# A change to a kernel

A Trainium2 kernel in Tile. Each change is traced through the code before it is run; then its result is given, and at the end why.

## The inputs

From the reference program:

~~~python
kernel_name = 'mk_adj_resnorm_d2_adj_512_ea45e1'
~~~

The reference program's inputs, by name, type and shape:

~~~text
x: float32 [3327, 512]
adj: float32 [3327, 3327]
L0_gnn_W: float32 [4, 512, 128]
L0_gnn_b: float32 [4, 128]
L0_gnn_a_self: float32 [4, 128]
L0_gnn_a_neigh: float32 [4, 128]
L1_gnn_W_sa: float32 [512, 512]
L1_gnn_a_sa: float32 [1, 1024]
L1_gnn_W_gcnb: float32 [512, 512]
L1_gnn_b_gcnb: float32 [512]
L1_gnn_Wa: float32 [1, 1024]
L1_gnn_ba: float32 [1]
L1_gnn_Wb: float32 [1, 1024]
L1_gnn_bb: float32 [1]
~~~

## The kernel

This version passes the check below. Parts that the changes do not touch are left out, as marked.

~~~python
from contextlib import ExitStack
import concourse.bass as bass
import concourse.tile as tile
from concourse import mybir
from concourse.masks import make_identity
from concourse._compat import with_exitstack
F32 = mybir.dt.float32
AF = mybir.ActivationFunctionType
ALU = mybir.AluOpType
AX = mybir.AxisListType
PSUM = bass.MemoryType.PSUM
P = 128
LN_EPS = 1e-5
I32 = mybir.dt.int32
BF16 = mybir.dt.bfloat16
BIG = 1e30
NEG = 1e10
NG = (12, 14)
S = 24
CAPS = (14, 12, 11, 10, 9, 9, 8, 8, 7, 6, 6, 5) + (14, 13, 11, 10, 10, 9, 9, 8, 8, 7, 7, 6, 5, 4)
STAIRS = (50, 30, 18, 11, 7, 5, 3, 2, 1, 1)
LW = 32
ND = 25
LEVELS = 4
U = 6
GB = 7
AT = 12
NCOL = 8
GRP = 4
CH = 512
def halves_of(nt):
    return [
        [m0 + 4 * c + s for s in range(4) for c in range(4) if m0 + 4 * c + s < m1] for m0, m1 in ((0, 16), (16, nt))
    ]
def pairs_of(nt):
    ms = sum(halves_of(nt), [])
    return list(zip(ms[::2], ms[1::2]))
def row_bcast(src, n, offset=0):
    return bass.AP(tensor=src.tensor, offset=src.offset + offset, ap=[[0, P], [1, n]])
def load_rows(nc, dst, src, rows):
    cut = rows - rows % 16
    if cut:
        nc.sync.dma_start(dst[:cut], src[:cut])
    if cut < rows:
        nc.sync.dma_start(dst[cut:rows], src[cut:rows])
def top8(nc, pool, dst, src, width, tag, i):
    for r in range(S // 8):
        nc.vector.max(dst[:, 8 * r : 8 * r + 8], src)
        if 8 * (r + 1) < S:
            rest = pool.tile([P, width], F32, tag=f"top{tag}", name=f"top{tag}{i}_{r}", bufs=2)
            nc.vector.match_replace(rest, dst[:, 8 * r : 8 * r + 8], src, 0.0)
            src = rest
# ... lines 53 to 77 left out
):
    nc = tc.nc
    N, F = out.shape
    NP = x.shape[0]
    H, FO = a_self.shape
    KT = F // P
    NT = NP // P
    assert len(CAPS) == NT == sum(NG) and NP == N + 1
    HC = F // 2 + H
    ROW = F + 2 * H
    chunks = list(range(0, NP, CH))
    T0 = (0, NG[0])
    B = len(STAIRS)
# ... lines 91 to 93 left out
    const = ctx.enter_context(tc.tile_pool(name="const", bufs=1))
    dram = ctx.enter_context(tc.tile_pool(name="dram", bufs=1, space=bass.MemoryType.DRAM))
    table0 = dram.tile([NP, ROW], F32, name="table0")
    table1 = dram.tile([NP, ROW], F32, name="table1")
    own1 = dram.tile([NG[1] * P, 2, ROW], F32, name="own1")
    lists0 = dram.tile([NG[0] * P, LW], I32, name="lists0")
    def scatter(group, dst, rows, src, last=None):
        put = nc.gpsimd.indirect_dma_start(
            out=dst, out_offset=bass.IndirectOffsetOnAxis(ap=rows, axis=0), in_=src, in_offset=None,
            bounds_check=last, oob_is_err=last is None,
        ).ins
        tc.declare_no_dep(put, group=group, reason="their rows are disjoint")
        tc.add_to_no_dep_group(group, put)
        nc.gpsimd.nop(nofuse=True)
    x1a = ctx.enter_context(tc.tile_pool(name="x1a", bufs=1))
    x1 = [x1a.tile([P, NG[0], ROW], F32, name="x1a"), None]
    srt = [const.tile([P, n, LW], I32, name=f"srt{i}") for i, n in enumerate(NG)]
    ident = const.tile([P, P], F32, name="ident")
    ones = const.tile([P, P], F32, name="ones")
    bias0 = const.tile([P, F], F32, name="bias0")
    bias_g = const.tile([P, F], F32, name="bias_g")
    bias8 = const.tile([P, NCOL], F32, name="bias8")
    ovf = const.tile([P, NT, 3], F32, name="ovf")
    v1 = const.tile([P, KT, NCOL], F32, name="v1")
    v1sum = const.tile([P, NCOL], F32, name="v1sum")
    selves = const.tile([P, NT], F32, name="selves")
    to_row = const.tile([P, P], F32, name="to_row")
    to_node = const.tile([P, P], F32, name="to_node")
    step_of = const.tile([P, B], F32, name="step_of")
    no_step = const.tile([P, B], F32, name="no_step")
    ids2 = [const.tile([P, 1], I32, name=f"ids2_{g}") for g in range(2)]
    es2 = [const.tile([P, H], F32, name=f"es2_{g}") for g in range(2)]
    def place(j):
        return (0, j) if j < NG[0] else (1, j - NG[0])
    def own(j):
        g, i = place(j)
        return srt[g][:, i, 0:1]
    def row1(j):
        g, i = place(j)
        return x1[g][:, i, :]
    def slots(j):
        return S + 1 if j in T0 else CAPS[j] + 1
    ls = ctx.enter_context(tc.tile_pool(name="ls", bufs=1, side="right"))
    p0 = tc.alloc_tile_pool(name="p0", bufs=1, side="right")
    psl = tc.alloc_tile_pool(name="psl", bufs=1, space=PSUM, side="right")
    pj = tc.alloc_tile_pool(name="pj", bufs=1, side="left")
    psf = tc.alloc_tile_pool(name="psf", bufs=2, space=PSUM, side="left")
    w0 = pj.tile([P, KT, 2, HC], F32, name="w0")
    nc.sync.dma_start(w0, W0)
    a_rows = []
    for s, a in enumerate((a_neigh, a_self)):
        a_row = pj.tile([P, F], F32, name=f"a_row{s}")
        nc.scalar.dma_start(a_row, row_bcast(a, F))
        a_rows.append(a_row)
    xcs = {}
    def load_x(i):
        if i < len(chunks):
            cw = min(CH, NP - chunks[i])
            xc = xcs[i] = pj.tile([P, KT, CH], F32, tag="xc", name=f"xc{i}", bufs=3)
            nc.sync.dma_start(xc[:, :, :cw], xB[i] if cw == CH else xL)
    halves = halves_of(NT)
    loaded = {}
    def load_adj(i):
        cw = min(CH, NP - chunks[i])
        for q, (a, b) in enumerate(pairs_of(NT)):
            at = p0.tile([P, 2, CH], F32, tag="at", name=f"at{i}_{a}", bufs=AT)
            nc.sync.dma_start(at[:, :, :cw], adjB[i, q] if cw == CH else adjL[q])
            ones_of = at.bitcast(BF16).rearrange("p t (n w) -> p t n w", w=2)[:, :, :cw, 1]
            loaded[i, a], loaded[i, b] = ones_of[:, 0], ones_of[:, 1]
    load_x(0)
    wsa0 = pj.tile([P, KT, F], F32, name="wsa0")
    nc.scalar.dma_start(wsa0, W_sa.rearrange("(k p) o -> p k o", p=P))
    asa_rows = []
    for s in range(2):
        a_row = pj.tile([P, F], F32, name=f"asa_row{s}")
        nc.scalar.dma_start(a_row, row_bcast(a_sa, F, s * F))
        asa_rows.append(a_row)
    load_x(1)
    for i in range(len(chunks)):
        load_adj(i)
        load_x(i + 2)
    nc.vector.memset(ones, 1.0)
    make_identity(nc, ident)
    pow2 = p0.tile([P, 4, 32], BF16, name="pow2")
    nc.gpsimd.memset(pow2, 0.0)
    pq = p0.tile([P, 8], I32, name="pq")
    nc.gpsimd.iota(pq, pattern=[[-16, 8]], base=0, channel_multiplier=1)
    inside = p0.tile([P, 8], F32, name="inside")
    nc.vector.tensor_scalar(inside, pq, 0, None, ALU.is_ge)
    upto = p0.tile([P, 8], F32, name="upto")
    nc.vector.tensor_scalar(upto, pq, 15, None, ALU.is_le)
    nc.vector.tensor_mul(inside, inside, upto)
    nc.vector.tensor_scalar(inside, inside, 256.0, None, ALU.mult)
    nc.vector.tensor_scalar(pq, pq, 127, None, ALU.add)
    nc.vector.tensor_scalar(pq, pq, 23, None, ALU.logical_shift_left)
    for s in range(4):
        nc.vector.tensor_mul(pow2[:, s, 8 * s : 8 * s + 8], inside, pq.bitcast(F32))
    less1 = p0.tile([P, P], BF16, name="less1")
    nc.vector.tensor_scalar(less1, ident, -1.0, None, ALU.mult)
    blk = p0.tile([P, 2], F32, name="blk")
    nc.gpsimd.iota(
        blk, pattern=[[P, 2]], base=0, channel_multiplier=1, allow_small_or_imprecise_dtypes=True
    )
    NM = max(NG)
    degs = p0.tile([P, ND, NM], F32, name="degs")
    nc.gpsimd.iota(
        degs, pattern=[[-1, ND], [0, NM]], base=ND - 1, channel_multiplier=0,
        allow_small_or_imprecise_dtypes=True,
    )
    before = p0.tile([P, P], F32, name="before")
    nc.gpsimd.memset(before, 1.0)
    nc.gpsimd.affine_select(
        before, before, pattern=[[1, P]], compare_op=ALU.is_gt, fill=0.0, base=0, channel_multiplier=-1
    )
    all1 = p0.tile([P, ND * NM], F32, name="all1")
    nc.gpsimd.memset(all1, 1.0)
    st0 = p0.tile([P, NG[0], LW], I32, name="st0")
    nc.gpsimd.memset(st0, 0)
    nc.gpsimd.iota(st0[:, :, 0], pattern=[[P, NG[0]]], base=0, channel_multiplier=1)
    nc.gpsimd.iota(st0[:, :, S + 1], pattern=[[P, NG[0]]], base=0, channel_multiplier=1)
    count = dict(channel_multiplier=1, allow_small_or_imprecise_dtypes=True)
    W1 = S + 2 + H
    st1 = ls.tile([P, NG[1], W1], F32, name="st1")
    nc.gpsimd.iota(st1[:, :, 0], pattern=[[P, NG[1]]], base=NG[0] * P, **count)
    nc.gpsimd.iota(st1[:, :, S + 1], pattern=[[P, NG[1]]], base=0, **count)
    ids_f = p0.tile([P, NT], F32, name="ids_f")
    nc.gpsimd.iota(ids_f, pattern=[[P, NT]], base=0, **count)
    count["channel_multiplier"] = 0
    columns = ls.tile([P, P], F32, name="columns")
    nc.gpsimd.iota(columns, pattern=[[1, P]], base=0, **count)
    tiles_ = ls.tile([P, NG[1], 1], F32, name="tiles_")
    nc.gpsimd.iota(tiles_[:, :, 0], pattern=[[1, NG[1]]], base=0, **count)
    def st(t):
        return (st0[:, t, :], st0[:, t, S + 2 : S + 2 + H].bitcast(F32)) if t < NG[0] else (
            st1[:, t - NG[0], :], st1[:, t - NG[0], S + 2 : S + 2 + H]
        )
    for s in range(2):
        for hh in range(2):
            prod = pj.tile([P, KT, 2, FO], F32, tag="prod", name=f"prod{s}_{hh}", bufs=4)
            (nc.vector, nc.gpsimd)[s].tensor_mul(
                prod,
                w0[:, :, hh, 0 : 2 * FO].rearrange("p k (h o) -> p k h o", h=2),
                a_rows[s][:, hh * 2 * FO : (hh + 1) * 2 * FO]
                .rearrange("p (k h o) -> p k h o", k=1, h=2)
                .to_broadcast([P, KT, 2, FO]),
            )
            nc.vector.tensor_reduce(w0[:, :, s, 2 * FO + 2 * hh : 2 * FO + 2 * hh + 2], prod, AX.X, ALU.add)
    zrow = pj.tile([1, ROW], F32, name="zrow")
    nc.gpsimd.memset(zrow, 0.0)
    nc.gpsimd.memset(zrow[:, F : F + 1], BIG)
    nc.gpsimd.dma_start(table1[N:NP, :], zrow)
    pad = p0.tile([P, 1], F32, name="pad")
    nc.gpsimd.memset(pad, 0.0)
    nc.gpsimd.affine_select(
# ... lines 248 to 261 left out
    for s in range(2):
        for k in range(KT):
            prod = pj.tile([P, F], F32, tag="prod1", name=f"sprod{s}_{k}", bufs=2)
# ... lines 265 to 268 left out
    in_step = p0.tile([P, P], F32, name="in_step")
# ... lines 270 to 282 left out
    deg = [p0.tile([P, n], F32, name=f"deg{i}") for i, n in enumerate(NG)]
    def features(t):
        i = t * P // CH
        xc = xcs[i]
        o = t * P - chunks[i]
        pf = psf.tile([P, 2, 512], F32, tag="pf", name=f"pf{t}")
        for k, hh in ((k, hh) for hh in range(2) for k in range(KT)):
            nc.tensor.matmul(
                pf[:, hh, :HC], xc[:, k, o : o + P], w0[:, k, hh, :], start=(k == 0), stop=(k == KT - 1)
            )
        row = pj.tile([P, ROW], F32, tag="row", name=f"row{t}", bufs=4)
        nc.scalar.copy(row[:, 0:F].rearrange("p (h o) -> p h o", h=2), pf[:, :, 0 : F // 2])
        nc.scalar.activation(
            row[:, F : F + H], pf[:, 0, F // 2 : HC], AF.Identity, bias=pad if t == NT - 1 else 0.0
        )
        nc.scalar.copy(row[:, F + H : ROW], ids_f[:, t : t + 1].to_broadcast([P, H]))
        nc.scalar.copy(st(t)[1], pf[:, 1, F // 2 : HC])
        nc.gpsimd.dma_start(table0[t * P : (t + 1) * P, :], row)
    widths = [32 * ((len(ms) + 3) // 4) for ms in halves]
    vs, pvs, ents, cands, codes_left = {}, {}, {}, {}, {}
    def span(i):
        t0 = chunks[i] // P
        return (t0, min(CH, NP - chunks[i]) // P, *place(t0))
    def make_codes(i):
        own0, nt = span(i)[:2]
        v = vs[i] = p0.tile([P, 2, CH], F32, tag="v", name=f"v{i}", bufs=2)
        for half, ms in enumerate(halves):
            pc = psl.tile([P, CH], F32, tag=f"pc{half}", name=f"pc{half}_{i}")
# ... lines 311 to 325 left out
    def turn_codes(i):
        for j in range(span(i)[1]):
            if j % 2 == 0:
                two = psl.tile([P, 2, 2 * P], F32, tag="pv", name=f"pv{i}_{j}", bufs=2)
            pv = pvs[i, j] = two[:, j % 2, :]
            for half, w in enumerate(widths):
                nc.tensor.transpose(
                    pv[:, half * P : half * P + w], vs[i][:w, half, j * P : (j + 1) * P], ident[:w, :w]
                )
    def top_codes(i):
        ent = ents[i] = p0.tile([P, 4, S], F32, tag="ent", name=f"ent{i}", bufs=2)
        for j in range(span(i)[1]):
            top8(nc, p0, ent[:, j, :], pvs[i, j][:, : P + widths[1]], P + widths[1], "v", f"{i}_{j}")
    def decode(i):
        _, nt, _, _ = span(i)
        ent = ents[i]
        bn = p0.tile([P, 4, S], I32, tag="bn", name=f"bn{i}")
        nc.vector.tensor_copy(bn[:, :nt], ent[:, :nt])
        nc.vector.tensor_scalar(bn[:, :nt], bn[:, :nt], 255, None, ALU.bitwise_and)
        code = codes_left[i] = p0.tile([P, 4, S], F32, tag="code", name=f"code{i}")
        nc.vector.tensor_sub(code[:, :nt], ent[:, :nt], bn[:, :nt])
        cand = cands[i] = p0.tile([P, 4, LEVELS, S], F32, tag="cand", name=f"cand{i}")
        bit = p0.tile([P, 4, S], F32, tag="bit", name=f"bit{i}")
# ... lines 349 to 353 left out
            nc.vector.tensor_sub(code[:, :nt], code[:, :nt], bit[:, :nt])
    def pick(i):
        t0, nt, g, l0 = span(i)
        nc.vector.tensor_reduce(ovf[:, t0 : t0 + nt, 0], codes_left[i][:, :nt], AX.X, ALU.max)
        nc.vector.tensor_scalar(ovf[:, t0 : t0 + nt, 1], ents[i][:, :nt, S - 1], -255.0, None, ALU.add)
        key = p0.tile([P, 4, S], F32, tag="key", name=f"key{i}")
        for j in range(nt):
            top8(nc, p0, key[:, j, :], cands[i][:, j].rearrange("p l s -> p (l s)"), LEVELS * S, "c", t0 + j)
        nc.vector.tensor_scalar(ovf[:, t0 : t0 + nt, 2], key[:, :nt, S - 1], -255.0, None, ALU.add)
        some = p0.tile([P, 4, S], F32, tag="some", name=f"some{i}")
        nc.vector.tensor_scalar(some[:, :nt], key[:, :nt], 255.5, None, ALU.is_gt)
        nc.vector.tensor_reduce(deg[g][:, l0 : l0 + nt], some[:, :nt], AX.X, ALU.add)
        low = p0.tile([P, 4, S], I32, tag="low", name=f"low{i}")
        nc.vector.tensor_copy(low[:, :nt], key[:, :nt])
        nc.vector.tensor_scalar(low[:, :nt], low[:, :nt], 255, 4, ALU.bitwise_and, ALU.logical_shift_left)
        nc.vector.tensor_scalar(
            key[:, :nt].bitcast(I32), key[:, :nt].bitcast(I32), 23, None, ALU.logical_shift_right
        )
        nc.vector.tensor_add(low[:, :nt], low[:, :nt], key[:, :nt].bitcast(I32))
        nc.vector.scalar_tensor_tensor(
            some[:, :nt], low[:, :nt], float(-135 - N), some[:, :nt], ALU.add, ALU.mult
        )
        nc.vector.tensor_scalar(
            (st0, st1)[g][:, l0 : l0 + nt, 1 : S + 1], some[:, :nt], float(N), None, ALU.add
        )
    hot = {}
    def rank_a(g):
        n = NG[g]
        oh = p0.tile([P, ND * NM], F32, tag="oh", name=f"oh{g}")[:, : ND * n]
        nc.vector.tensor_tensor(
            oh.rearrange("p (v t) -> p v t", v=ND), degs[:, :, :n],
            deg[g].rearrange("p (o t) -> p o t", o=1).to_broadcast([P, ND, n]), ALU.is_equal,
        )
        hot[g] = oh
    def rank_b(g):
        n = NG[g]
        w = ND * n
        oh = hot[g]
        tot = psl.tile([P, CH], F32, tag="pc0", name=f"tot{g}")
        nc.tensor.matmul(tot[:, :w], ones, oh, start=True, stop=True)
        pre = psl.tile([P, CH], F32, tag="pc1", name=f"pre{g}")
        nc.tensor.matmul(pre[:, :w], before, oh, start=True, stop=True)
        tots = p0.tile([P, ND * NM], F32, tag="tots", name=f"tots{g}")[:, :w]
        nc.vector.tensor_copy(tots, tot[:, :w])
        cum = p0.tile([P, ND * NM], F32, tag="cum", name=f"cum{g}")[:, :w]
        nc.vector.tensor_tensor_scan(cum, all1[:, :w], tots, 0.0, ALU.mult, ALU.add)
        nc.vector.tensor_sub(cum, cum, tots)
        nc.vector.tensor_add(cum, cum, pre[:, :w])
        nc.vector.tensor_mul(cum, cum, oh)
        rk = p0.tile([P, NM], F32, tag="rk", name=f"rk{g}")
        nc.vector.tensor_reduce(rk[:, :n], cum.rearrange("p (v t) -> p t v", v=ND), AX.X, ALU.add)
        ranki = p0.tile([P, NM], I32, tag="ranki", name=f"ranki{g}", bufs=2)
        nc.vector.tensor_copy(ranki[:, :n], rk[:, :n])
        ranks[g] = rk
        if g == 0:
            return ranki
        ti = p0.tile([P, NM], I32, name="ti")
        nc.vector.tensor_scalar(ti[:, :n], ranki[:, :n], 7, None, ALU.logical_shift_right)
        nc.vector.tensor_scalar(ranki[:, :n], ranki[:, :n], P - 1, None, ALU.bitwise_and)
        to = ls.tile([P, 2, NM], F32, name="to")
        nc.vector.tensor_copy(to[:, 0, :n], ti[:, :n])
        nc.vector.tensor_copy(to[:, 1, :n], ranki[:, :n])
        return to
    ranks = {}
    tasks = []
    def later(n):
        for task in tasks[:n]:
            task()
        del tasks[:n]
    def sort0(ranki):
        put = lambda t: scatter("lists0", lists0[:, :], ranki[:, t : t + 1], st(t)[0])
        tasks.extend(lambda t=t: put(t) for t in range(NG[0]))
        tasks.append(lambda: nc.gpsimd.dma_start(srt[0], lists0.rearrange("(t p) w -> p t w", p=P)))
        tasks.extend(lambda j=j: own_x(j) for j in range(NG[0]))
    in_place = []
    def sort1(to, t0, t1):
        n = NG[1]
        if t0 == 0:
            in_place.append(ps.tile([P, KT * P], F32, tag="pt", name="sorted1")[:, : n * W1])
        for t in range(t0, t1):
            row_is = ls.tile([P, P], F32, tag="row_is", name=f"row_is{t}", bufs=2)
            nc.vector.tensor_scalar(row_is, columns, to[:, 1, t : t + 1], None, ALU.is_equal)
            spread = ls.tile([P, n, W1], F32, tag="spread", name=f"spread{t}", bufs=2)
            nc.vector.scalar_tensor_tensor(
                spread, tiles_.to_broadcast([P, n, W1]), to[:, 0, t : t + 1],
                st1[:, t : t + 1, :].to_broadcast([P, n, W1]), ALU.is_equal, ALU.mult,
            )
            nc.tensor.matmul(
                in_place[0], row_is, spread.rearrange("p t w -> p (t w)"), start=(t == 0), stop=(t == n - 1)
            )
        if t1 == n:
            by_tile = in_place[0].rearrange("p (t w) -> p t w", t=n)
            nc.vector.tensor_copy(srt[1][:, :, : S + 2], by_tile[:, :, : S + 2])
            nc.vector.tensor_copy(srt[1][:, :, S + 2 : W1].bitcast(F32), by_tile[:, :, S + 2 :])
    def own_x(j):
        nc.gpsimd.indirect_dma_start(
            out=row1(j)[:, 0:F], out_offset=None, in_=x, in_offset=bass.IndirectOffsetOnAxis(ap=own(j), axis=0)
        )
    def covered():
        for g, n in enumerate(NG):
            past = over[:, T0[g] : T0[g] + n, :]
            nc.vector.scalar_tensor_tensor(past, srt[g][:, :, 1 : S + 1], N, past, ALU.is_lt, ALU.mult)
        bad = m0.tile([P, 4], F32, name="bad")
        nc.vector.tensor_reduce(bad[:, 0:1], ovf, AX.XY, ALU.max)
        nc.vector.tensor_scalar(bad[:, 0:1], bad[:, 0:1], 0.0, None, ALU.is_gt)
        nc.vector.tensor_reduce(bad[:, 1:2], over, AX.XY, ALU.max)
        nc.vector.tensor_scalar(selves, selves, 1.0, None, ALU.not_equal)
        nc.vector.tensor_reduce(bad[:, 2:3], selves, AX.X, ALU.max)
        nc.vector.tensor_reduce(bad[:, 3:4], bad[:, 0:3], AX.X, ALU.add)
        pb = psx.tile([P, B * H], F32, tag="pcol", name="pbad", bufs=2)
        nc.tensor.matmul(pb[:, 0:1], ones, bad[:, 3:4], start=True, stop=True)
        nc.vector.tensor_copy(flag, pb[0:1, 0:1])
    ts = iter(range(NT))
    def more(n):
        for _ in range(n):
            t = next(ts, None)
            if t is not None:
                features(t)
                later(3)
    def stairs_ready():
        both = psl.tile([P, 2, 2 * P], F32, tag="pv", name="stairs", bufs=2)
        nc.tensor.transpose(both[:, 0, :P], to_row, ident)
        nc.tensor.transpose(both[:, 1, :P], in_step, ident)
        nc.vector.tensor_copy(to_node, both[:, 0, :P])
        nc.vector.tensor_copy(step_of, both[:, 1, :B])
    def climb(g, pool, psum):
        of = pool.tile([P, B + H], F32, tag="of", name=f"of{g}")
        nc.vector.tensor_copy(of[:, :B], srt[g][:, 0, C0 + 1 : S + 1])
        nc.vector.tensor_copy(of[:, B:], srt[g][:, 0, S + 2 : S + 2 + H].bitcast(F32))
        nc.tensor.matmul(psum, to_row, of, start=True, stop=True)
        nc.vector.tensor_mul(of[:, :B], psum[:, :B], step_of)
        id_ = pool.tile([P, 1], F32, tag="id_", name=f"id_{g}")
        nc.vector.tensor_reduce(id_, of[:, :B], AX.X, ALU.add)
        nc.vector.tensor_copy(ids2[g], id_)
        nc.vector.tensor_copy(es2[g], psum[:, B:])
    NC0 = NG[0] * P // CH
    assert NG[0] * P % CH == 0
    more(3)
    stairs_ready()
    rankis = [None, None]
    for i in range(len(chunks)):
        make_codes(i)
        more(1)
        if i == NC0:
            rankis[0] = rank_b(0)
            sort0(rankis[0])
        turn_codes(i)
        if i == NC0 + 2:
            climb(0, p0, psl.tile([P, CH], F32, tag="pc1", name="climb0")[:, : B + H])
        top_codes(i)
        decode(i)
        pick(i)
        if i == NC0 - 1:
            rank_a(0)
        if i == NC0:
            with nc.allow_non_contiguous_dma(reason="a word of a row"):
                nc.scalar.dma_start(
                    table0[: NG[0] * P, F + H : F + H + 1].rearrange("(t p) w -> p t w", p=P),
                    ranks[0][:, : NG[0]].rearrange("p (t w) -> p t w", w=1),
                )
        more(4)
    later(len(tasks))
    rank_a(1)
    rankis[1] = rank_b(1)
    psf.release()
    pj.release()
    gp = ctx.enter_context(tc.tile_pool(name="gp", bufs=1))
    m0 = tc.alloc_tile_pool(name="m0", bufs=2, side="left")
    ps = ctx.enter_context(tc.tile_pool(name="ps", bufs=1, space=PSUM))
    def gather(table, j):
        g, i = place(j)
        ahead = 0 if table is table1 else 1 + g
        c = CAPS[j] + ahead
        more = j in T0
        n = (c + more + U - 1) // U
        w = (c + more + n - 1) // n
        got = []
        for q0 in range(0, c + more, w):
            m = min(w, c - q0)
            buf = gp.tile([P, U, ROW], F32, tag="g", name=f"g_{nc.next_id()}", bufs=GB)
            for q in range(q0, q0 + m):
                s = q - ahead + 1
                if ahead == 2 and q < 2:
                    if q == 0:
                        nc.gpsimd.indirect_dma_start(
                            out=buf[:, 0:2, :].rearrange("p t w -> p (t w)"), out_offset=None,
                            in_=own1.rearrange("n t w -> n (t w)"),
                            in_offset=bass.IndirectOffsetOnAxis(ap=srt[g][:, i, S + 1 : S + 2], axis=0),
                        )
                    continue
                nc.gpsimd.indirect_dma_start(
                    out=buf[:, q - q0, :], out_offset=None, in_=table[:, :],
                    in_offset=bass.IndirectOffsetOnAxis(ap=srt[g][:, i, s : s + 1], axis=0),
                )
            o = 1 if ahead == 2 and q0 == 0 else 0
            if m > o:
                got.append((q0 + o - ahead + 1, m - o, buf, o))
        if more:
            stair[j] = buf[:, m, :]
            nc.gpsimd.indirect_dma_start(
                out=stair[j], out_offset=None, in_=table[:, :],
                in_offset=bass.IndirectOffsetOnAxis(ap=ids2[g][:, 0:1], axis=0),
            )
        return got
    stair = {}
    def to_nodes(pool, psum, name, cols):
        n = cols.shape[1]
        spread = pool.tile([P, B, n], F32, tag=f"spread{n}", name=f"spread_{name}")
        nc.vector.tensor_tensor(
            spread, step_of.rearrange("p (b o) -> p b o", o=1).to_broadcast([P, B, n]),
            cols.rearrange("p (o n) -> p o n", o=1).to_broadcast([P, B, n]), ALU.mult,
        )
        out = psum[:, : B * n]
        nc.tensor.matmul(out, to_node, spread.rearrange("p b n -> p (b n)"), start=True, stop=True)
        return out.rearrange("p (b n) -> p b n", b=B)
    def to_rows(pool, psum, name, weights):
        n = weights.shape[2]
        out = psum[:, : B * n]
        nc.tensor.matmul(out, to_row, weights.rearrange("p b n -> p (b n)"), start=True, stop=True)
        own_step = pool.tile([P, B, n], F32, tag=f"own_step{n}", name=f"own_step_{name}")
        nc.vector.tensor_tensor(
            own_step, out.rearrange("p (b n) -> p b n", b=B),
            step_of.rearrange("p (b o) -> p b o", o=1).to_broadcast([P, B, n]), ALU.mult,
        )
        w2 = pool.tile([P, n], F32, tag=f"w2_{n}", name=f"w2_{name}")
        nc.vector.tensor_reduce(w2, own_step.rearrange("p b n -> p n b"), AX.X, ALU.add)
        return w2
    def stats(pool, y, mv):
        st6 = pool.tile([P, 6], F32, tag="st6", name=f"st6_{nc.next_id()}")
        nc.vector.bn_stats(st6, y)
        nc.vector.bn_aggr(mv, st6)
    def rsqrt(pool, mv, n, tag):
        v = pool.tile([P, GRP], F32, tag="rv", name=f"rv{tag}")[:, :n]
        r = pool.tile([P, GRP], F32, tag="rr", name=f"rr{tag}")[:, :n]
        t = pool.tile([P, GRP], F32, tag="rt", name=f"rt{tag}")[:, :n]
        d = pool.tile([P, GRP], F32, tag="rd", name=f"rd{tag}")[:, :n]
# ... lines 590 to 598 left out
    class Norm:
        def __init__(self, pool, tag, ends):
            self.pool, self.tag, self.ends = pool, tag, ends
            self.first, self.mv = 0, None
        def add(self, k, y):
            if self.mv is None:
                self.mv = self.pool.tile([P, GRP, 2], F32, tag="mv", name=f"mv{self.tag}{k}")
            stats(self.pool, y, self.mv[:, k - self.first, :])
            if k not in self.ends:
                return None
            n = k - self.first + 1
            done = (self.first, *rsqrt(self.pool, self.mv, n, f"{self.tag}{k}"))
            self.first, self.mv = k + 1, None
            return done
    first = list(range(NG[0]))
    second = list(range(NG[0], NT))
    order0 = first[-2:][::-1] + first[:-2] + second[-3:-2]
    few, many = second[-2:-1] + second[-4:6:-1], second[:7]
    while few or many:
        order0 += many[:1] + few[:1]
        few, many = few[1:], many[1:]
    order0 += second[-1:]
    assert sorted(order0) == list(range(NT))
    got, ws, accs, ws2 = {}, {}, {}, {}
    def weigh_a(j):
        c = slots(j)
        g, i = place(j)
        w = ws[j] = m0.tile([P, S + 1, H], F32, tag="w", name=f"w{j}", bufs=3)
# ... lines 627 to 629 left out
        if j in T0:
            logit = m0.tile([P, H], F32, tag="logit", name=f"logit{j}")
            nc.vector.tensor_add(logit, stair[j][:, F : F + H], es2[g])
            small = psx.tile([P, B * H], F32, tag="pcol", name=f"to_nodes{j}", bufs=2)
# ... lines 634 to 638 left out
        mx = m0.tile([P, 1, H], F32, tag="mx", name=f"mx{j}")
# ... lines 640 to 643 left out
            a = max(s0, 1)
            nc.scalar.copy(srt[g][:, i, a : s0 + n], buf[:, o + a - s0 : o + n, F + H])
        if j in T0:
            nc.scalar.copy(ids2[g], stair[j][:, F + H : F + H + 1])
    def weigh_b(j):
        c, w = slots(j), ws[j]
        den = m0.tile([P, 1, H], F32, tag="den", name=f"den{j}")
        nc.vector.tensor_reduce(den[:, 0, :], w[:, :c].rearrange("p s h -> p h s"), AX.X, ALU.add)
        nc.vector.reciprocal(den, den)
        nc.vector.tensor_mul(w[:, :c], w[:, :c], den.to_broadcast([P, c, H]))
        if j in T0:
            small = psx.tile([P, B * H], F32, tag="pcol", name=f"to_rows{j}", bufs=2)
            ws2[j] = to_rows(m0, small, f"n{j}", w[:, C0 + 1 :, :])
    def attend(j, lean):
        w = ws[j]
        acc = accs[j] = ps.tile([P, F], F32, tag="acc", name=f"acc{j}", bufs=2)
        if not lean:
            nc.tensor.matmul(acc, ident, bias0, start=True, stop=False)
        for s0, n, buf, o in got[j]:
            for s in range(s0, s0 + n):
                gv = buf[:, o + s - s0, 0:F].rearrange("p (h o) -> p h o", h=H)
                if s % 3 == 2:
                    for h in range(H):
                        nc.scalar.activation(gv[:, h, :], gv[:, h, :], AF.Copy, scale=w[:, s, h : h + 1])
                else:
                    nc.vector.tensor_tensor(
                        gv, gv, w[:, s, :].rearrange("p (h o) -> p h o", o=1).to_broadcast([P, H, FO]), ALU.mult
                    )
                row = buf[:, o + s - s0, 0:F]
                if lean and s == 0:
                    nc.vector.tensor_add(row, row, bias0)
                    row0 = row
                    continue
                if lean and s == 1:
                    nc.vector.tensor_add(row, row, row0)
                nc.tensor.matmul(
                    acc, ident, row, start=(lean and s == 1), stop=(s == CAPS[j] and j not in T0)
                )
        if j in T0:
            gv = stair[j][:, 0:F].rearrange("p (h o) -> p h o", h=H)
            nc.vector.tensor_tensor(
                gv, gv, ws2[j].rearrange("p (h o) -> p h o", o=1).to_broadcast([P, H, FO]), ALU.mult
            )
            nc.tensor.matmul(acc, to_node, stair[j][:, 0:F], start=False, stop=True)
    turned = {}
    def columns1(j):
        pt = turned[j] = psx.tile([P, KT, P], F32, tag="pt", name=f"x1t{j}", bufs=2)
        for k in range(KT):
            nc.tensor.transpose(pt[:, k, :], row1(j)[:, k * P : (k + 1) * P], ident)
    def columns2(j):
        xt1 = m0.tile([P, KT, P], F32, tag="xt1", name=f"xt1_{j}")
        nc.scalar.copy(xt1, turned[j])
        pcol = psx.tile([P, B * H], F32, tag="pcol", name=f"pcol{j}", bufs=2)[:, :NCOL]
        for k in range(KT):
            nc.tensor.matmul(pcol, xt1[:, k, :], v1[:, k, :], start=(k == 0), stop=(k == KT - 1))
        turned[j] = pcol
    def columns3(j):
        nc.vector.tensor_copy(row1(j)[:, F : F + NCOL], turned[j])
    def publish(j, scale, shift):
        row = row1(j)[:, 0:F]
        nc.scalar.activation(row, row, AF.Identity, scale=scale, bias=shift)
        col = row1(j)[:, F : F + NCOL]
        t = m0.tile([P, NCOL], F32, tag="shifted", name=f"shifted{j}")
        nc.vector.scalar_tensor_tensor(t, v1sum, shift, bias8, ALU.mult, ALU.add)
        nc.vector.scalar_tensor_tensor(col, col, scale, t, ALU.mult, ALU.add)
        if j < NG[0]:
            put = nc.sync.dma_start(table1[j * P : (j + 1) * P, :], row1(j)).ins
            tc.add_to_no_dep_group("table1", put)
        else:
            scatter("table1", table1[:, :], own(j), row1(j), N - 1)
    AHEAD = 3
    for i in range(AHEAD):
        got[order0[i]] = gather(table0, order0[i])
    nc.sync.dma_start(own1[:, 0, :], xo)
    nc.sync.dma_start(own1[:, 1, :], table0[NG[0] * P : NP, :])
    psl.release()
    p0.release()
    x1b = ctx.enter_context(tc.tile_pool(name="x1b", bufs=1, side="right"))
    x1[1] = x1b.tile([P, NG[1], ROW], F32, name="x1b")
    over = x1b.tile([P, NT, S], F32, name="over")
    psx = tc.alloc_tile_pool(name="psx", bufs=1, space=PSUM, side="right")
    psum = psx.tile([P, B * H], F32, tag="pcol", name="pv1sum", bufs=2)[:, :NCOL]
    for k in range(KT):
        nc.tensor.matmul(psum, ones, v1[:, k, :], start=(k == 0), stop=(k == KT - 1))
    nc.vector.tensor_copy(v1sum, psum)
    norm = Norm(m0, "n0", {3, 7, 11, 15, 19, 22, 24, 25})
    weigh_a(order0[0])
    weigh_b(order0[0])
    ready = [[], []]
    for i in range(NT + 3):
        if i + AHEAD < NT:
            j = order0[i + AHEAD]
            got[j] = gather(table0, j)
        for args in ready[0]:
            publish(*args)
        ready = [ready[1], []]
        if 2 <= i < NT + 2:
            columns2(order0[i - 2])
        if i < NT:
            attend(order0[i], i >= 3)
        if 0 < i <= NT:
            j = order0[i - 1]
            y = row1(j)[:, 0:F]
            xj = y if j < NG[0] else got[j][0][2][:, 0, 0:F]
            nc.vector.scalar_tensor_tensor(y, accs[j], 0.0, xj, ALU.max, ALU.add)
            columns1(j)
            done = norm.add(i - 1, y)
            if done:
                k0, scale, shift = done
                ready[1] = [
                    (order0[k], scale[:, k - k0 : k - k0 + 1], shift[:, k - k0 : k - k0 + 1]) for k in range(k0, i)
                ]
        if 2 <= i < NT + 2:
            columns3(order0[i - 2])
        if 0 < i <= 7:
            sort1(rankis[1], 2 * i - 2, 2 * i)
        if i == 8:
            climb(1, m0, psx.tile([P, B * H], F32, tag="pcol", name="climb1", bufs=2)[:, : B + H])
        if i == NG[0]:
            nc.vector.memset(over, 0.0)
            for j, c in enumerate(CAPS):
                if j in T0:
                    nc.vector.tensor_scalar(over[:, j, c:S], no_step, 0.0, None, ALU.is_lt)
                else:
                    nc.vector.memset(over[:, j, c:S], 1.0)
        if i + 1 < NT:
            weigh_a(order0[i + 1])
            weigh_b(order0[i + 1])
    covered()
    psx.release()
    m0.release()
    w1 = ctx.enter_context(tc.tile_pool(name="w1", bufs=1, side="right"))
    m1 = ctx.enter_context(tc.tile_pool(name="m1", bufs=2))
    ps1 = ctx.enter_context(tc.tile_pool(name="ps1", bufs=1, space=PSUM, side="right"))
    wsa = w1.tile([P, KT, F], F32, name="wsa")
    nc.sync.dma_start(wsa, W_sa.rearrange("(k p) o -> p k o", p=P))
    wg = w1.tile([P, KT, F], F32, name="wg")
    nc.sync.dma_start(wg, W_g.rearrange("(k p) o -> p k o", p=P))
    by_len = sorted(range(NT), key=lambda j: CAPS[j])
    order, last, mid = by_len[2:7], by_len[:2][::-1], by_len[7:]
    half = len(mid) // 2
    short, long = mid[:half], mid[half:][::-1]
    long = [long[k] for k in (2, 0, 3, 1)] + long[4:]
    while short or long:
        order += long[:1] + short[:1]
        short, long = short[1:], long[1:]
    order += last
    ew, gates, sums, plain, proj, zs, stair_sum = {}, {}, {}, {}, {}, {}, {}
    def own_score(j):
        ew[j] = m1.tile([P, S + 1], F32, tag="e", name=f"e{j}", bufs=3)
        nc.scalar.copy(ew[j][:, 0:1], row1(j)[:, F + 6 : F + 7])
    def weights_a(j):
        c = slots(j)
        e = ew[j]
        gate = gates[j] = m1.tile([P, 12], F32, tag="gate", name=f"gate{j}", bufs=5)
        if j in T0:
            small = ps1.tile([P, B * H], F32, tag="small", name=f"to_nodes1_{j}")
# ... lines 801 to 823 left out
    def weights_b(j):
        c, e, gate = slots(j), ew[j], gates[j]
        nc.vector.tensor_scalar(gate[:, 2:3], gate[:, 2:3], 1e-5, None, ALU.add)
        nc.vector.tensor_scalar(gate[:, 0:2], gate[:, 0:2], 0.5, 0.5, ALU.mult, ALU.add)
        nc.vector.reciprocal(gate[:, 2:3], gate[:, 2:3])
        nc.vector.tensor_scalar(e[:, :c], e[:, :c], gate[:, 2:3], gate[:, 0:1], ALU.mult, ALU.mult)
        if j in T0:
            small = ps1.tile([P, B * H], F32, tag="small", name=f"to_rows1_{j}")
            ws2[j] = to_rows(m1, small, f"l1_{j}", e[:, C0 + 1 :].rearrange("p (b o) -> p b o", o=1))
    def paired(j):
        left = 4 + (CAPS[j] >= 13)
        got_ = set()
        for s0, n, g, _ in got[j]:
            for i in range(0, n - 1, 2):
                if left:
                    got_.add(s0 + i)
                    left -= 1
        return got_
    def scaled_first(j):
        sw = sums[j] = m1.tile([P, F], F32, tag="sw", name=f"sw{j}")
        nc.scalar.activation(sw, row1(j)[:, 0:F], AF.Copy, scale=ew[j][:, 0:1])
        if j in T0:
            scaled = m1.tile([P, F], F32, tag="scaled", name=f"scaled{j}", bufs=1)
            nc.scalar.activation(scaled, stair[j][:, 0:F], AF.Copy, scale=ws2[j])
            stair_sum[j] = ps1.tile([P, F], F32, tag="stair", name=f"stair_sum{j}")
            nc.tensor.matmul(stair_sum[j], to_node, scaled, start=True, stop=True)
# ... lines 850 to 862 left out
    def plain_sum(j, sums_of_two):
# ... lines 864 to 873 left out
        if not sums_of_two:
            plain[j] = ps.tile([P, F], F32, tag="acc", name=f"acc1_{j}", bufs=2)
        rows = double if sums_of_two else single
        for i, (to, row) in enumerate(rows):
# ... lines 878 to 881 left out
    def turn(j, half):
        src = sums[j] if half == 0 else zs[j, "sp"]
        pt = (ps, ps1)[half].tile([P, KT, P], F32, tag="pt", name=f"pt{half}_{j}")
        for k in range(KT):
            nc.tensor.transpose(pt[:, k, :], src[:, k * P : (k + 1) * P], ident)
        sT = zs[j, half] = m1.tile([P, KT, P], F32, tag=f"sT{half}", name=f"sT{half}_{j}")
        nc.scalar.copy(sT, pt)
    def project(j, half):
        sT, wt = zs[j, half], (wsa, wg)[half]
        if half == 0:
            proj[j] = ps1.tile([P, F], F32, tag="po", name=f"po{j}", bufs=2)
        for k in range(KT):
            nc.tensor.matmul(proj[j], sT[:, k, :], wt[:, k, :], start=(half + k == 0), stop=(half + k == KT))
    ends = {3, 7, 11, 15, 19, 22, 24, 25}
    norm = Norm(m1, "n1", ends)
    at_ = lambda i: order[i] if 0 <= i < NT else None
    for i in range(3):
        got[at_(i)] = gather(table1, at_(i))
# ... lines 900 to 904 left out
    for i in range(NT + 3):
# ... lines 906 to 910 left out
        if jp is not None:
            sp = zs[jp, "sp"] = m1.tile([P, F], F32, tag="sp", name=f"sp{jp}")
# ... lines 913 to 918 left out
        if jpp is not None:
            za = zs[jpp] = m1.tile([P, F], F32, tag="za", name=f"za{jpp}", bufs=GRP + 3)
# ... lines 921 to 970 left out
):
    nc = tc.nc
    N, F = x.shape
    H, _, FO = W0.shape
    KT = F // P
    NT = (N + P - 1) // P
    NFULL = N // P
    def rows(t):
        return min(P, N - t * P)
    def load_adjT(dst, t0, g, n0, nw):
        if rows(t0 + g - 1) == P:
            nc.sync.dma_start(
                dst[:, :g, :nw],
                adjT[t0 * P : (t0 + g) * P, n0 : n0 + nw].rearrange("(t p) n -> p t n", p=P),
            )
        else:
            assert g == 1
            load_rows(nc, dst[:, 0, :nw], adjT[t0 * P : N, n0 : n0 + nw], N - t0 * P)
    def groups(g):
        full = [(t, min(g, NFULL - t)) for t in range(0, NFULL, g)]
        return full + ([(NFULL, 1)] if NFULL < NT else [])
    const = ctx.enter_context(tc.tile_pool(name="const", bufs=1))
    ident = const.tile([P, P], F32, name="ident")
    make_identity(nc, ident)
    ones = const.tile([P, 32], F32, name="ones")
    nc.vector.memset(ones, 1.0)
    eps = const.tile([P, 1], F32, name="eps")
    nc.vector.memset(eps, LN_EPS)
    nbig = const.tile([P, 1], F32, name="nbig")
    nc.vector.memset(nbig, -BIG)
    bias0 = const.tile([P, F], F32, name="bias0")
    nc.sync.dma_start(bias0, row_bcast(b0, F))
    bias_g = const.tile([P, F], F32, name="bias_g")
    nc.sync.dma_start(bias_g, row_bcast(b_g, F))
    bias_ab = const.tile([P, 2], F32, name="bias_ab")
    nc.sync.dma_start(bias_ab[:, 0:1], row_bcast(ba, 1))
    nc.sync.dma_start(bias_ab[:, 1:2], row_bcast(bb, 1))
    ecol = const.tile([P, NT, 2 * H], F32, name="ecol")
    nc.vector.memset(ecol, 0.0)
    en02 = const.tile([P, NT, H], F32, name="en02")
    rcol = const.tile([P, NT, 2, H], F32, name="rcol")
    x1_pool = ctx.enter_context(tc.tile_pool(name="x1", bufs=1))
    x1 = x1_pool.tile([P, NT, F], F32, name="x1")
    def transpose_bcast(dst, col, nr):
        nc.tensor.transpose(dst, col.to_broadcast([nr, P]), ident[:nr, :nr])
    def normalise(pool, t0, tiles, stats):
        nt = len(tiles)
        rstd = pool.tile([P, 4], F32, tag="rstd", name=f"rstd{t0}")
# ... lines 1019 to 1032 left out
    with tc.tile_pool(name="feats", bufs=1) as feats_pool:
        feats = feats_pool.tile([P, NT, F], F32, name="feats")
        with tc.tile_pool(name="p0", bufs=1) as p0, tc.tile_pool(name="p0s", bufs=2) as p0s, tc.tile_pool(
            name="p0ps", bufs=2, space=PSUM
        ) as ps0:
            w0 = p0.tile([P, KT, H, FO], F32, name="w0")
            for h in range(H):
                nc.sync.dma_start(w0[:, :, h, :], W0[h].rearrange("(k p) o -> p k o", p=P))
            v0 = p0.tile([P, KT, 2 * H], F32, name="v0")
            for s, a in enumerate((a_self, a_neigh)):
                a_row = p0s.tile([P, F], F32, tag="a_row", name=f"a_row{s}")
                nc.sync.dma_start(a_row, row_bcast(a, F))
                for k in range(KT):
                    prod = p0s.tile([P, H, FO], F32, tag="prod", name=f"prod{s}_{k}")
                    nc.vector.tensor_mul(prod, w0[:, k], a_row.rearrange("p (h o) -> p h o", h=H))
                    nc.vector.tensor_reduce(v0[:, k, s * H : (s + 1) * H], prod, AX.X, ALU.add)
            enrow = p0.tile([P, H, N], F32, name="enrow")
            CH = 2 * P
            for c0 in range(0, N, CH):
                cw = min(CH, N - c0)
                xc = p0s.tile([P, KT, CH], F32, tag="xc", name=f"xc{c0}")
                nc.sync.dma_start(xc[:, :, :cw], xT[:, c0 : c0 + cw].rearrange("(k p) n -> p k n", p=P))
                for t in range(c0 // P, (c0 + cw + P - 1) // P):
                    r, o = rows(t), t * P - c0
                    pe = ps0.tile([P, 2 * H], F32, tag="pe", name=f"pe{t}")
                    pf = ps0.tile([P, F], F32, tag="pf", name=f"pf{t}")
# ... lines 1059 to 1066 left out
                    pr = ps0.tile([P, H, P], F32, tag="pr", name=f"pr{t}")
# ... lines 1068 to 1071 left out
            mx = p0.tile([P, NT, H, NC3], F32, name="mx")
            nc.vector.memset(mx, 0.0)
            MC = (N + NC3 - 1) // NC3
            for t in range(NT):
                r = rows(t)
                for c in range(NC3):
                    m0, mw = c * MC, min(MC, N - c * MC)
                    ar = p0s.tile([P, MC], F32, tag="ar", name=f"ar{t}_{c}", bufs=3)
                    load_rows(nc, ar[:, :mw], adj[t * P : t * P + r, m0 : m0 + mw], r)
                    nc.scalar.activation(ar[:r, :mw], ar[:r, :mw], AF.Identity, bias=nbig[:r], scale=BIG)
                    for h in range(H):
                        junk = p0s.tile([P, MC], F32, tag="junk", name=f"junk{t}_{c}_{h}", bufs=1)
# ... lines 1084 to 1088 left out
            cmax = p0.tile([P, NT, H], F32, name="cmax")
# ... lines 1090 to 1096 left out
        NB, G = 512, 4
        with tc.tile_pool(name="m0", bufs=2) as m0p, tc.tile_pool(name="m0o", bufs=1, space=PSUM) as pso, tc.tile_pool(
            name="m0t", bufs=2, space=PSUM
        ) as pst:
            for n0 in range(0, N, NB):
                nw = min(NB, N - n0)
                tiles = list(range(n0 // P, (n0 + nw + P - 1) // P))
                rr = m0p.tile([P, 2, H, NB], F32, tag="rr", name=f"rr{n0}")
                for j, t in enumerate(tiles):
                    r = rows(t)
                    for s in range(2):
                        pt = pst.tile([P, H, P], F32, tag="pt", name=f"prr{t}_{s}")
# ... lines 1109 to 1111 left out
                po = [pso.tile([P, NB], F32, tag=f"po{h}", name=f"po{h}_{n0}") for h in range(H)]
                psum_e = pso.tile([P, NB], F32, tag="pse", name=f"pse_{n0}")
                for t0, g in groups(G):
                    mb = m0p.tile([P, G, NB], F32, tag="mb", name=f"mb{n0}_{t0}")
# ... lines 1116 to 1118 left out
                    for t in range(t0, t0 + g):
                        r = rows(t)
                        e = m0p.tile([P, H, NB], F32, tag="e", name=f"e{n0}_{t}", bufs=3)
# ... lines 1122 to 1144 left out
                oT = m0p.tile([P, H, NB], F32, tag="oT", name=f"oT{n0}", bufs=1)
                sT = m0p.tile([P, NB], F32, tag="sT", name=f"sT{n0}", bufs=1)
# ... lines 1147 to 1149 left out
                stats = m0p.tile([P, 4, 2], F32, tag="stats", name=f"stats{n0}")
                for j, t in enumerate(tiles):
                    r = rows(t)
                    xt = m0p.tile([P, F], F32, tag="xt", name=f"xt{t}")
                    load_rows(nc, xt, x[t * P : t * P + r, :], r)
                    pt = pst.tile([P, H, P], F32, tag="pt", name=f"po_t{t}")
                    for h in range(H):
                        nc.tensor.transpose(pt[:r, h, :], oT[:, h, j * P : j * P + r], ident)
                    pd = pst.tile([P, H, 32], F32, tag="pd", name=f"pd{t}", bufs=1)
                    nc.tensor.transpose(pd[:r].rearrange("p h q -> p (h q)"), sT[:, j * P : j * P + r], ident)
                    rden = m0p.tile([P, H, 1], F32, tag="rden", name=f"rden{t}")
# ... lines 1161 to 1167 left out
                    st6 = m0p.tile([P, 6], F32, tag="st6", name=f"st6_{t}")
# ... lines 1169 to 1171 left out
    hg = ctx.enter_context(tc.tile_pool(name="hg", bufs=1))
    hf = hg.tile([P, NT, F], F32, name="hf")
    gf = hg.tile([P, NT, F], F32, name="gf")
    NCOL = 6
    pc = hg.tile([P, NT, NCOL], F32, name="pc")
    nc.vector.memset(pc, 0.0)
    scol = hg.tile([P, NT, 4], F32, name="scol")
    gbias = hg.tile([P, NT, 2], F32, name="gbias")
    with tc.tile_pool(name="p1", bufs=1) as p1, tc.tile_pool(name="p1s", bufs=2) as p1s, tc.tile_pool(
        name="p1ps", bufs=2, space=PSUM
    ) as ps1:
        wsa = p1.tile([P, KT, F], F32, name="wsa")
        nc.sync.dma_start(wsa, W_sa.rearrange("(k p) o -> p k o", p=P))
        wg = p1.tile([P, KT, F], F32, name="wg")
        nc.sync.dma_start(wg, W_g.rearrange("(k p) o -> p k o", p=P))
        v1 = p1.tile([P, KT, NCOL], F32, name="v1")
        for s in range(2):
            a_row = p1s.tile([P, F], F32, tag="a_row", name=f"asa_row{s}")
            nc.sync.dma_start(a_row, row_bcast(a_sa, F, s * F))
            for k in range(KT):
                prod = p1s.tile([P, F], F32, tag="prod", name=f"sprod{s}_{k}")
# ... lines 1193 to 1199 left out
        for t in range(NT):
            r = rows(t)
            pt = ps1.tile([P, KT, P], F32, tag="pt", name=f"x1t{t}")
            for k in range(KT):
                nc.tensor.transpose(pt[:, k, :r], x1[:r, t, k * P : (k + 1) * P], ident[:r, :r])
            xt1 = p1s.tile([P, KT, P], F32, tag="xt1", name=f"xt1_{t}")
            nc.scalar.copy(xt1[:, :, :r], pt[:, :, :r])
            pcol = ps1.tile([P, NCOL], F32, tag="pcol", name=f"pcol{t}")
            ph = ps1.tile([P, F], F32, tag="ph", name=f"ph{t}")
            pg = ps1.tile([P, F], F32, tag="pg", name=f"pg{t}")
# ... lines 1210 to 1221 left out
    NJ, G = 3, 4
    NB = NJ * P
    with tc.tile_pool(name="m1", bufs=2) as m1p, tc.tile_pool(name="m1o", bufs=1, space=PSUM) as pso, tc.tile_pool(
        name="m1t", bufs=2, space=PSUM
    ) as pst:
        for n0 in range(0, N, NB):
            nw = min(NB, N - n0)
            tiles = list(range(n0 // P, (n0 + nw + P - 1) // P))
            srow = m1p.tile([P, 2, NB], F32, tag="srow", name=f"srow{n0}")
            for j, t in enumerate(tiles):
                r = rows(t)
                pt = pst.tile([P, 2, P], F32, tag="pt", name=f"psr{t}")
# ... lines 1234 to 1236 left out
            acc = m1p.tile([P, 3, NB], F32, tag="acc", name=f"acc{n0}", bufs=1)
            nc.gpsimd.memset(acc, 0.0)
            pa = [pso.tile([P, F], F32, tag=f"pa{j}", name=f"pa{j}_{n0}") for j in range(len(tiles))]
            pb = [pso.tile([P, F], F32, tag=f"pb{j}", name=f"pb{j}_{n0}") for j in range(len(tiles))]
            for t0, g in groups(G):
                at = m1p.tile([P, G, NB], F32, tag="at", name=f"at{n0}_{t0}")
                load_adjT(at, t0, g, n0, nw)
                for t in range(t0, t0 + g):
                    r = rows(t)
                    a = at[:r, t - t0, :nw]
                    e = m1p.tile([P, NB], F32, tag="e", name=f"e1_{n0}_{t}", bufs=3)
                    mb = m1p.tile([P, NB], F32, tag="mb", name=f"mb1_{n0}_{t}")
# ... lines 1249 to 1266 left out
            stats = m1p.tile([P, 4, 2], F32, tag="stats", name=f"stats1_{n0}")
            for j, t in enumerate(tiles):
                r = rows(t)
                pd = pst.tile([P, 3], F32, tag="pt", name=f"pd1_{t}")
# ... lines 1271 to 1274 left out
                gate = m1p.tile([P, 4], F32, tag="gate", name=f"gate{t}")
# ... lines 1276 to 1282 left out
                za = m1p.tile([P, F], F32, tag="za", name=f"za{t}")
                zb = m1p.tile([P, F], F32, tag="zb", name=f"zb{t}")
# ... lines 1285 to 1290 left out
                st6 = m1p.tile([P, 6], F32, tag="st6", name=f"st6b_{t}")
# ... lines 1292 to 1297 left out
def gat_then_gated_gnn(tc, x, xT, xB, xL, adj, adjT, adjB, adjL, diag, xo, W0, W0B, b0, a_self, a_neigh, *rest):
    N = adj.shape[0]
    with tc.tile_pool(name="flag", bufs=1) as pool:
        flag = pool.tile([1, 1], I32, name="flag")
        sparse_pass(tc, flag, x, xB, xL, adjB, adjL, diag, xo, W0B, b0, a_self, a_neigh, *rest)
        with tc.If(tc.nc.values_load(flag[0:1, 0:1]) > 0):
            dense_pass(tc, x[:N], xT, adj, adjT, W0, b0, a_self, a_neigh, *rest)
def laid_out(x, adj, W0):
    import numpy as np
    F = x.shape[1]
    pad = -x.shape[0] % P
    xp = np.pad(x, [(0, pad), (0, 0)])
    NP = xp.shape[0]
# ... lines 1311 to 1314 left out
    H, _, FO = W0.shape
# ... lines 1316 to 1330 left out
_INS = {
# ... lines 1332 to 1343 left out
def kernel(**inputs):
# ... lines 1345 to 1351 left out
    for name, a in laid.items():
        a = np.ascontiguousarray(a)
        arrays[f"in_{name}"] = a
        args[name] = nc.dram_tensor(f"in_{name}", a.shape, mybir.dt.from_np(a.dtype), kind="ExternalInput").ap()
    shape = np.asarray(inputs["x"]).shape
    out = nc.dram_tensor("out_0", shape, F32, kind="ExternalOutput").ap()
# ... lines 1358 to 1361 left out
~~~

## The check

Each version is built for the chip and then run in the instruction-level simulator with its race detector on. The run must end, and the outputs must be finite and agree with the reference within bounds. A version can fail by a data race, a semaphore race, a deadlock, NaN or inf, wrong values, a read of memory that it has not written, or a refusal by the build. The simulator fills memory that was never written with NaN and refuses most reads of bytes that still belong to an earlier tile. Tile gives a tile its slot at its first write; tiles of one tag take their slots in the order in which the code first writes them, while other ready work may be reordered; a deadlock over slots is found when the kernel is built.

## Change 1, to the kernel above

~~~diff
--- before.py
+++ after.py
@@ -171,7 +171,10 @@
     load_x(1)
     for i in range(len(chunks)):
         load_adj(i)
-        load_x(i + 2)
+        if i < 3:
+            load_x(i + 2)
+        if i >= 2:
+            load_x(i + 3)
     nc.vector.memset(ones, 1.0)
     make_identity(nc, ident)
     pow2 = p0.tile([P, 4, 32], BF16, name="pow2")
@@ -424,7 +427,6 @@
         put = lambda t: scatter("lists0", lists0[:, :], ranki[:, t : t + 1], st(t)[0])
         tasks.extend(lambda t=t: put(t) for t in range(NG[0]))
         tasks.append(lambda: nc.gpsimd.dma_start(srt[0], lists0.rearrange("(t p) w -> p t w", p=P)))
-        tasks.extend(lambda j=j: own_x(j) for j in range(NG[0]))
     in_place = []
     def sort1(to, t0, t1):
         n = NG[1]
@@ -469,7 +471,7 @@
             t = next(ts, None)
             if t is not None:
                 features(t)
-                later(3)
+            later(3)
     def stairs_ready():
         both = psl.tile([P, 2, 2 * P], F32, tag="pv", name="stairs", bufs=2)
         nc.tensor.transpose(both[:, 0, :P], to_row, ident)
@@ -488,7 +490,7 @@
         nc.vector.tensor_copy(es2[g], psum[:, B:])
     NC0 = NG[0] * P // CH
     assert NG[0] * P % CH == 0
-    more(3)
+    more(6)
     stairs_ready()
     rankis = [None, None]
     for i in range(len(chunks)):
@@ -714,6 +716,8 @@
     AHEAD = 3
     for i in range(AHEAD):
         got[order0[i]] = gather(table0, order0[i])
+    for j in order0[: NG[0]]:
+        own_x(j)
     nc.sync.dma_start(own1[:, 0, :], xo)
     nc.sync.dma_start(own1[:, 1, :], table0[NG[0] * P : NP, :])
     psl.release()
~~~

### Trace

1. Hunks in order.
 - Load loop: changes the order of `load_x` calls among `load_adj`; touches tag `xc` (bufs=3), tag `at` (12) and the sync queue.
 - `sort0`: drops the 12 `own_x` tasks.
 - `more`: `later(3)` now runs even when no feature tile is left.
 - `more(3)` becomes `more(6)`; touches `pf`, `row`, `st0`/`st1` and `table0`.
 - After the first three gathers: `own_x(j)` for `order0[: NG[0]]`, which writes `x1[0]` and reads `srt[0]`.

2. Is every chunk of x loaded exactly once? NT is 26, so NP is 3328 and `chunks` has 7 entries, the last 256 wide. Before the loop: x0, x1. At i=0: x2. At i=1: x3. At i=2: both conditions hold, x4 then x5. At i=3: only `load_x(6)`. At i=4 to 6 the arguments are 7 to 9, which `if i < len(chunks)` drops. Each is loaded once, and `xc` first writes stay in order 0 to 6.

3. Feature schedule by hand. `more(6)` gives tiles 0-5. Iteration 0: 6, then 7-10. Iteration 1: 11, then 12-15. Iteration 2: 16, then 17-20. Iteration 3: 21, then 22-25. Iteration 4 on: none.

4. Can TensorE and the sync loads wait in a ring? Sync order is x0, x1, adj0, x2, adj1, x3, adj2, x4, x5, adj3, x6, adj4. Tiles 4 and 5 precede `make_codes(0)` and need x1, which stands before adj0. Tile 8 needs x2, after adj0, and comes after `make_codes(0)`. Tile 12 needs x3, after adj1, and comes after `make_codes(1)`. Tile 16 needs x4, after adj2, and follows `make_codes(2)`. Tile 20 closes iteration 2 and needs x5, still ahead of adj3. Tiles 24 and 25 close iteration 3 and need x6, behind adj3 but ahead of adj4; `make_codes(3)` has already consumed adj3.

5. The other direction is slot release. x3 waits for tiles 0-3, x4 for 4-7 (iteration 0), x5 for 8-11 (the last at iteration 1), x6 for 12-15 (end of iteration 1). Each adjacency chunk has 13 pairs on 12 slots, so its thirteenth load waits for earlier pairs, consumed by `make_codes` of that chunk or before. x5 sits before adj3 and waits only on iteration 1 work, which needs adj1 at most. No edge points back.

6. Do more early features disturb others? `pf` and `row` rotate on 2 and 4 slots with readers inside `features`; `stairs_ready` uses `psl`, another pool. `ids_f`, `pad`, `w0` and `st0` are written in code above. The rank column write to `table0[: NG[0] * P, F + H : ...]` covers tiles 0-11, traced in iteration 3 after tile 11, so the rank still lands last. Tiles 22-25 write rows from 2816 up, disjoint from it.

7. Are the queued tasks run before `climb(0)` at i=5? NC0 is 12*128/512 = 3. `sort0` runs at i=3 after `more(1)`, leaving 12 scatters and one load of `srt[0]`. `more(4)` then runs 4*3 = 12 scatters. At i=4 no tile remains, but the dedented `later(3)` runs the `srt[0]` load within `more(1)`. The climb at i=5 reads a written `srt[0]`. Scatter sources `st(t)`, t<12, were completed by tile 11 and by `pick(2)`.

8. Does the moved `own_x` cover all rows? `order0` starts 11, 10, 0, ..., 9; its first 12 entries are exactly tiles 0-11, so `row1(j)` stays in `x1[0]`, whose pool exists from the start. `x1[1]`, still None, is not touched. The first reader is `scalar_tensor_tensor(y, accs[j], 0.0, xj, ...)` at i=1, traced later.

9. Is the index `own(j)` still the node id? `weigh_a` overwrites `srt` through `nc.scalar.copy(srt[g][:, i, a : s0 + n], ...)` with `a = max(s0, 1)`, so column 0 survives; it is also traced after the gathers. Parts of `weigh_a` are left out, but it is called only after the moved reads, and Tile orders a later write behind them.

10. Pools and queue: first gathers take 1, 2 and 3 buffers of `g` (6 of 7), unchanged; `own_x` takes none. Its DMAs target SBUF from DRAM input `x`, needing neither released `pj` nor `psl`/`p0`. The Trainium skill's DMA page says same-queue DMAs are not ordered by the queue; the `srt[0]` load to `own_x` edge is a tracked tile dependency with a completion wait. No space is added.

11. Weighing: the riskiest new accesses are x5 taking chunk 2's slot ahead of adj3, closed by tile 11 falling in iteration 1, and `srt[0]` before `climb(0)`, closed by the dedented `later(3)`. No fault was found; the forecast is a pass.

Verdict before the run: it passes the check (chance of passing: 91 in 100).

### Result

The version passed the check.

## Why change 1 passed

A near version read memory that it had not written, or went out of bounds:

~~~text
RuntimeError: Attempt to read data for sbuf tensor srt0_74 (id: 8) accessed memory that's uninitialized
~~~

From that version to this one:

~~~diff
--- before.py
+++ after.py
@@ -472,5 +472,5 @@
             if t is not None:
                 features(t)
-                later(3)
+            later(3)
     def stairs_ready():
         both = psl.tile([P, 2, 2 * P], F32, tag="pv", name="stairs", bufs=2)
~~~

The weakest place is the load of `srt[0]`, which must be issued before `climb(0, ...)` at i=5 reads it. `sort0` at i=3 queues 12 scatters and, as the 13th task, `nc.gpsimd.dma_start(srt[0], ...)`. With `more(6)` the features run out in iteration 3: tiles 0-5 come first, then 5 tiles in each of iterations 0 to 3, 26 in all. The four tiles that follow `sort0` (22-25) drain 4*3 = 12 tasks, exactly the scatters.

In the near version `later(3)` stands under `if t is not None`. No tile is left at i=4, so the load stays queued until `later(len(tasks))` after the loop. `climb` then copies from `srt[g][:, 0, C0 + 1 : S + 1]`, which nothing has written. The message names `srt0_74`, the tile named `srt0`; the reading instruction is not named, so `climb` is the likely reader.

With `later(3)` dedented, the first trip of `more(1)` at i=4 issues the load although no tile remains. In the starting kernel `more(3)` left tiles 23-25 for i=4, which protected the guarded line. The rule is from the code and the message: the writer must be traced before the reader, since Tile derives dependencies from traced accesses and cannot order a read behind a later write.

The trace in hindsight. The forecast was right. Step 7 decided it: 13 tasks, 12 drained at i=3, the load at i=4 through the dedented `later(3)`, the climb at i=5. The recount of tiles per iteration, the sync order, 13 pairs per chunk, the `xc` releases, row 2816, the first 12 entries of `order0` and the 1, 2 and 3 gather buffers agrees with the code. Step 7 did not compute what the guarded line would have done, though step 11 named that line as the closure. Step 9 touched left-out lines of `weigh_a` and said so; step 6 took `pad` as written although its `affine_select` is partly left out. The pass settles the slot-cycle doubt of steps 4 and 5 and the moved `own_x` for the simulator; a chip run is not run.

To carry over. When work is drained from a queue by calls tied to another loop's items, and a change consumes those items earlier, count the calls left after the queue is filled and confirm that each queued writer is issued before its first reader.
